# A change to a kernel

A Trainium2 kernel in raw Bass. Each change is traced through the code before it is run; then its result is given, and at the end why.

## The inputs

From the reference program:

~~~python
kernel_name = 'mk_gnn_preln_d2_gnn_r8_84fc8e'
~~~

The reference program's inputs, by name, type and shape:

~~~text
x: float32 [6250, 128]
src: int32 [200000]
dst: int32 [200000]
edge_attr_128: float32 [200000, 128]
L0_gnn_W_msg: float32 [256, 128]
L0_gnn_b_msg: float32 [128]
L0_gnn_W_upd: float32 [256, 128]
L0_gnn_b_upd: float32 [128]
L0_gnn_gamma: float32 [128]
L0_gnn_beta: float32 [128]
L1_gnn_W1: float32 [128, 16]
L1_gnn_b1: float32 [16]
L1_gnn_W2: float32 [16, 128]
L1_gnn_b2: float32 [128]
~~~

## The kernel

This version passes the check below. Parts that the changes do not touch are left out, as marked.

~~~python
import concourse.bass as bass
from concourse import mybir
from contextlib import ExitStack
F32 = mybir.dt.float32
I32 = mybir.dt.int32
F16 = mybir.dt.float16
BF16 = mybir.dt.bfloat16
FP8 = mybir.dt.float8e4
U8 = mybir.dt.uint8
ALU = mybir.AluOpType
ACT = mybir.ActivationFunctionType
AX = mybir.AxisListType
# ... lines 13 to 21 left out
def gnn_kernel(nc, x, pairs, samples, src_l, dst_l, firsts, edges_T, W_msg, b_msg, W_upd, b_upd, gamma, beta, W1, b1, W2,
# ... lines 23 to 26 left out
    NT = -(-N // P)
    FULL = N // P
    TAIL = N - FULL * P
    NG = TILES // GT
# ... lines 31 to 38 left out
    WINDOWS = P // SUB
    PAIRS = WINDOWS // 2
# ... lines 41 to 57 left out
    assert D == P and 0 < LAST <= TILES and NT % 2 == 1 and NT % BT == 0 and PAIRS == NG and BT <= 2 * GT
    assert SP_ * SAMPLES * STRIDE == E and LG < NG and len(LAST_GROUPS) > NG - SG
    ctx = ExitStack()
    with ctx:
# ... lines 62 to 124 left out
        cell_hot = sb("cell_hot", [P, HB, WK, CELLS], BF16)
        low_hot = sb("low_hot", [P, HB, WK, P], BF16)
        over_junk = sb("over_junk", [P, 2, CELLS], BF16)
        tally = sb("tally", [P, 2, 2, PAIRS])
        tallies = sb("tallies", [P, 2, PAIRS])
# ... lines 130 to 195 left out
        is_high, is_below = (in_columns[:, u * SAMPLES * HIGHS:(u + 1) * SAMPLES * HIGHS]
                             .rearrange("p (n h) -> p n h", h=HIGHS) for u in range(2))
        AT_LOW = 2 * SAMPLES * HIGHS
        is_less = in_columns[:, AT_LOW:AT_LOW + SAMPLES * LOWS].rearrange("p (n l) -> p n l", l=LOWS)
        all_ones = in_columns[:, AT_LOW + SAMPLES * LOWS:AT_LOW + (SAMPLES + 1) * LOWS]
        assert LOWS <= SAMPLES and P + 7 * SAMPLES <= NT * HID and AT_LOW + (SAMPLES + 1) * LOWS <= HB * WK * CELLS
        def tiles_of(u):
            return slice(u * GT, min(u * GT + GT, NT))
        def width_of(u):
            return min(GT, NT - u * GT)
        def batch_of(u):
            return (u * GT + width_of(u) - 1) // BT
        def in_sem(name):
            return [sem(f"{name}{q}") for q in range(2)]
        src_in, dst_in, keys_in = in_sem("src_in"), in_sem("dst_in"), in_sem("keys_in")
        group_in = [sem(f"group{n}_in") for n in range(NG)]
        edges_in = [sem(f"edges{c}_in") for c in range(NS)]
        cells_stored = in_sem("cells_stored")
        (products, joined, msgs_ready, hot_ready, scattered, sum_added, cell_hots, half_done, pair_copied, columns,
         counted, tallied) = (sem("m_" + n) for n in (
             "products", "joined", "msgs_ready", "hot_ready", "scattered", "sum_added", "cell_hots", "half_done",
             "pair_copied", "columns", "counted", "tallied"))
        deg_dve, deg_act, u_dve, u_act, u_pe, z_steps, z_split, z_added, low_summed = (sem(n) for n in (
            "degree_vector", "degree_scalar", "update_vector", "update_scalar", "update_tensor", "z_steps", "z_split",
            "z_added", "low_blocks_summed"))
        columns_in, cols_done, cols_read, cols_added = (sem("columns_" + n) for n in (
            "loaded", "summed", "read", "added"))
        late_dve, late_act, late_pe, spare_used, finals, finals_in, wide_set, wide_in = (sem(n) for n in (
            "late_vector", "late_scalar", "late_tensor", "spare_used", "last_columns_summed", "last_columns_loaded",
            "wide_w2_cleared", "wide_w2_loaded"))
        LOW = 400
        COLUMNS = 12
        DEG_DVE, U_DVE, U_ACT, U_PE = 4, 12, 5, 3
        SLOTS = 4
        hot_apart = sem("m_hot_distances")
        FIRST_HOTS = NG
        def over_iterations(eng, emit):
            for k in range(NT):
                emit(k, k % 2, k // 2)
        def is_last(k):
            return isinstance(k, int) and k >= NT - 1
        def groups_of(k):
# ... lines 238 to 249 stand in the diff
            return None if is_last(k) else (k + 1, 1 - q, i + q, 0)
        def has_degree(k):
            return not is_first(k, 1) and not (isinstance(k, int) and k > NT)
        def has_update(k):
            return not is_first(k, 2) and not (isinstance(k, int) and k > NT + 1)
        def has_end(k):
            return not is_first(k, 3)
        def step_of(s, per, m, n):
            return s, m * per + n
        def window_base_of(m):
            return node_base[:, bass.ds(m, 1)]
        assert NT - FULL == 1 and QUADS * QT == FULL and BAND <= QT
        in_spare = spare[:, :].bitcast(FP8)
        LAST_QUAD = QUADS - 2
        def rows_of(quad):
            return quad * QT + QT - 1 + BAND
        batches = {}
        for quad in range(LAST_QUAD):
            rows = rows_of(quad)
            for j in range(3):
                lo, hi = rows * j // 3, rows * (j + 1) // 3
                mid = min(lo + COLS, hi)
                for n, d0, d1 in ((6, lo, mid), (7, mid, hi)):
                    if d1 > d0:
                        assert d1 - d0 <= COLS
                        batches[quad * QT + QT + 4 + j, n] = (len(batches), quad, d0, d1)
        def batches_until(k):
            return sum(b <= k for b, _ in batches)
        LATE = NT - LAST_QUAD * QT - QT
        in_h = hT[:, :, :].rearrange("p n f -> p (n f)").bitcast(FP8)
        in_sums = aggT[:, :].bitcast(FP8)
        H_ROWS = (NT - 2) * P * 4 // (LATE * P)
        SUM_ROWS = NT - 2 - H_ROWS
        def last_block(d, a):
            if d >= NT - 2:
                return cells[:, d % 2, :, :, :].rearrange("p a w d -> p a (w d)")[:, a, :]
            if a < NT - LATE:
                at = d * QT + a - LAST_QUAD * QT
                return in_spare[:, at * P:at * P + P]
            room, row = (in_h, d) if d < H_ROWS else (in_sums, d - H_ROWS)
            at = row * LATE + a - (NT - LATE)
            return room[:, at * P:at * P + P]
# ... lines 292 to 320 left out
        class Chain:
            def __init__(self, eng, s):
                self.eng, self.s, self.n = eng, s, 0
            def __call__(self, ins):
                self.n += 1
                ins.then_inc(self.s, 1)
                self.eng.wait_ge(self.s, self.n)
        with nc.Block() as block:
            @block.sync
            def _(sp):
                def load_rows(k, q):
                    sp.dma_start(src_rows[:, q, :], src_l[bass.ds(k, 1), :, :].rearrange("a p t -> p (a t)"))\
                      .then_inc(src_in[q], 16)
                    sp.dma_start(dst_rows[:, q, :], dst_l[bass.ds(k, 1), :, :].rearrange("a p t -> p (a t)"))\
                      .then_inc(dst_in[q], 16)
                def load_edges(k, c):
                    n = sum(groups_of(k)[c * SG:(c + 1) * SG]) * P
                    sp.dma_start(edge_in[:, c * SG * GT * P:c * SG * GT * P + n],
                                 edges_T[:, bass.ds(k * (TILES * P) + c * SG * GT * P, n)]).then_inc(edges_in[c], 16)
                def load_keys(k, q, windows):
                    for w in windows:
                        s = sp.value_load(window_starts[0:1, bass.ds(k * WINDOWS + w, 1)], min_val=0,
                                          max_val=E - WEDGES)
                        sp.dma_start(keys[:, q, w, :, :].rearrange("p j c -> p (j c)"),
                                     pairs[bass.ds(s, WEDGES), :].rearrange("(p j) c -> p (j c)", p=P))\
                          .then_inc(keys_in[q], 16)
                def store_cells(k, q):
                    sp.wait_ge(pair_copied, k * PAIRS + PAIRS)
                    sp.sem_inc(stood, 1)
                    sp.dma_start(adjacency[bass.ds(k, 1), :, :].rearrange("a p n -> (a p) n"),
                                 cells[:, q, :, :, :].rearrange("p a w d -> p (a w d)").bitcast(U8))\
                      .then_inc(cells_stored[q], 16)
                def emit(k, q, i):
                    if not is_last(k):
                        if k:
                            sp.wait_ge(joined, k * NG)
                            sp.sem_inc(stood, 1)
                            load_rows(k + 1, 1 - q)
                        at_least(sp, cell_hots, k * WINDOWS)
                        sp.sem_inc(stood, 1)
                    if 0 < k < NT - 1:
                        store_cells(k - 1, 1 - q)
# ... lines 363 to 373 stand in the diff
                            load_wide()
                def wait_stored(tiles):
                    for u in range(2):
                        sp.wait_ge(cells_stored[u], 16 * ((tiles + 1 - u) // 2))
                def load_columns(quad):
                    rows = rows_of(quad)
                    wait_stored(rows)
                    at_least(sp, cols_done, batches_until(quad * QT + QT + 3))
                    sp.dma_start(in_spare[:, 0:rows * QT * P].bitcast(U8).rearrange("p (d n) -> p d n", d=rows),
                                 adjacency[0:rows, :, quad * QT * P:(quad + 1) * QT * P].rearrange("d p n -> p d n"))\
                      .then_inc(columns_in, 16)
                def load_wide():
                    sp.wait_ge(wide_set, 1)
                    for t in range(QT):
                        sp.dma_start(w2_wide[t * HID:(t + 1) * HID, t * D:(t + 1) * D], W2).then_inc(wide_in, 16)
                        sp.dma_start(w2_wide[WIDE:WIDE + 1, t * D:(t + 1) * D], b2.unsqueeze(0)).then_inc(wide_in, 16)
                def load_last_columns():
                    wait_stored(NT - 2)
                    sp.wait_ge(*step_of(u_pe, U_PE, NT - 3, 1))
                    for room, d0, d1 in ((in_h, 0, H_ROWS), (in_sums, H_ROWS, NT - 2)):
                        n = (d1 - d0) * LATE * P
                        sp.dma_start(room[:, 0:n].bitcast(U8).rearrange("p (d n) -> p d n", d=d1 - d0),
                                     adjacency[d0:d1, :, (NT - LATE) * P:NT * P].rearrange("d p n -> p d n"))\
                          .then_inc(finals_in, 16)
                def load_row(t):
                    u = t % SLOTS_2
                    if t == 2:
                        sp.wait_ge(joined, (NT - 1) * NG + LG)
                    if t == 7:
                        sp.wait_ge(half_done, NT * WINDOWS)
                    if t == 8:
                        sp.wait_ge(scattered, (NT - 1) * NG + LG)
                    if t == 9:
                        sp.wait_ge(late_pe, 2)
                    if t == 10:
                        sp.wait_ge(spare_used, 1)
                    if t == 14:
                        sp.wait_ge(finals, len(final_banks))
                    if t >= SLOTS_2:
                        sp.wait_ge(sums_done, step_of_tile[t - SLOTS_2] + 1)
                    sp.dma_start(slots[u].bitcast(U8), adjacency[t:t + 1, :, :].rearrange("a p n -> (a p) n"))\
                      .then_inc(row_in[u], 16)
# ... lines 416 to 447 left out
                load_keys(0, 0, range(WINDOWS))
# ... lines 449 to 481 left out
            def _(dve):
                def begin():
# ... lines 484 to 488 left out
                    dve.memset(neg_exact[:, :], -EXACT)
                    dve.memset(tallies[:, :, :], 0.0).then_inc(tallied, 1)
                    dve.memset(w2_wide[:, :], 0.0).then_inc(wide_set, 1)
                    dve.memset(parts[0][:, :, 0:SPLIT], 0.0)
                    dve.memset(parts[0][:, :, SPLIT:SPLIT + 1], 1.0).then_inc(s_vc, 1)
                    set_iota()
                    statistics(0)
                    statistics(1)
                    scale(0)
                    scale(1)
                    statistics(2)
                    scale(2)
                    statistics(3)
                    scale(3)
                    split_samples()
                    for u in range(NU):
                        add_row(u)
                        if u in (1, 3, 5):
                            statistics(4 + u // 2)
                            scale(4 + u // 2)
                        if u == 2:
                            compare_highs()
                        if u == 4:
                            compare_lows()
                        if u == 6:
                            set_bases()
                            for m in range(4):
                                find_columns(0, 0, 0, m)
                            count_covered(0)
                        if u == 9:
                            set_starts()
                        if u in (8, 10):
                            statistics_x((u - 8) // 2)
                        if u == 11:
                            scale_x(0)
                    dve.wait_ge(s_pc, 4)
                    for n in range(NG + SG + 1):
                        if n >= 2 * SG and n % SG == 0:
                            add_sums(0, n // SG - 2)
                        if n + 1 < NG:
                            scale_x(n + 1)
                        if n + 2 < NG:
# ... lines 531 to 536 stand in the diff
                    for t in range(BT):
                        last = dve.bn_stats(stats[:, b, t, :], column_of(x_sb, b * BT + t))
                    last.then_inc(y_stats, 1)
                    dve.wait_ge(y_stats, b + 1)
                    for t in range(BT):
                        last = dve.bn_aggr(moments[:, b, t, :], stats[:, b, t, :])
                    last.then_inc(y_moments, 1)
                def scale(b):
                    dve.wait_ge(y_roots, b + 1)
                    dve.reciprocal(scales[:, b, :], roots[:, b, :]).then_inc(y_inverse, 1)
                    dve.wait_ge(y_inverse, b + 1)
                    dve.scalar_tensor_tensor(shifts[:, b, :], moments[:, b, :, 0], -1.0, scales[:, b, :], ALU.mult,
                                             ALU.mult).then_inc(y_scales, 1)
                def add_row(u):
                    dve.wait_ge(y_products, u + 1)
                    if u >= YB:
                        dve.wait_ge(y_stored[u % YB], 16 * (u // YB))
                    if u == 0:
                        dve.wait_ge(s_wm, 16 * 3)
                    w = width_of(u)
                    dve.tensor_tensor(y_rows[u % YB][:, 0:w, :], y_acc[u % 2][:, 0:w * D]
                                      .rearrange("p (t f) -> p t f", f=D), over(bm_sb[:, :], w), ALU.add)\
                       .then_inc(y_added, 1)
                def moments_of_x(n):
                    return stats[:, n % NB, 0:GT, :], moments[:, n % NB, 0:GT, :]
                def statistics_x(n):
                    of, to = moments_of_x(n)
                    dve.wait_ge(group_in[n], 16 * GT)
                    if n < NB:
                        dve.wait_ge(y_scales, n + 1)
                    else:
                        dve.wait_ge(x_scaled, n - NB + 1)
                    for t in range(GT):
                        last = dve.bn_stats(of[:, t, :], gathered[n][:, t, :])
                    last.then_inc(x_stats, 1)
                    dve.wait_ge(x_stats, n + 1)
                    for t in range(GT):
                        last = dve.bn_aggr(to[:, t, :], of[:, t, :])
                    last.then_inc(x_moments, 1)
                def scale_x(n):
                    dve.wait_ge(x_rooted, n + 1)
                    at_least(dve, x_normal, n - 1)
# ... lines 579 to 623 left out
                def find_columns(k, q, i, m):
                    d, inside = key_tmp[:, 0, :, :], key_tmp[:, 1, :, :]
                    tile = cell_of[:, q, :, :].bitcast(I32)
                    loc = dst_loc[:, q, :]
                    if m == 0:
                        dve.wait_ge(dst_in[q], i * 16 + 16)
                        if k >= 2:
                            dve.wait_ge(hot_ready, (k - 1) * NG)
                        ins = dve.tensor_tensor(loc.rearrange("p (s t) -> p s t", s=NS),
                                                dst_rows[:, q, :].rearrange("p (s t) -> p s t", s=NS),
                                                wide(firsts_f[:, bass.ds(k, 1), :].rearrange("p a s -> p (a s)"),
                                                     SG * GT), ALU.subtract)
                    elif m not in (4, 6):
                        dve.wait_ge(columns, k * COLUMNS + m)
                    if m == 1:
                        ins = dve.tensor_scalar(inside_span[:, :], loc, 0.0, None, ALU.is_ge)
                    if m == 2:
                        ins = dve.scalar_tensor_tensor(inside_span[:, :], loc, float(SPAN), inside_span[:, :],
                                                       ALU.is_lt, ALU.mult)
                    if m == 3:
                        ins = dve.scalar_tensor_tensor(inside_span[:, :], dst_rows[:, q, :], lag_base[:, bass.ds(k, 1)],
                                                       inside_span[:, :], ALU.is_ge, ALU.mult)
                    if m == 4:
                        dve.wait_ge(keys_in[q], i * 16 * WINDOWS + 16 * WINDOWS)
                        ins = dve.tensor_scalar(d, keys[:, q, :, :, 0], window_base_of(k), None, ALU.subtract)
                    if m == 5:
                        ins = dve.tensor_tensor(d, d, window_base[:, :, :], ALU.subtract)
                    if m == 6:
                        ins = dve.tensor_scalar(tile, keys[:, q, :, :, 1], 7, None, ALU.logical_shift_right)
                    if m == 7:
                        ins = dve.tensor_scalar(inside, d, 1.0, None, ALU.is_ge)
                    if m == 8:
                        ins = dve.scalar_tensor_tensor(inside, d, float(SUB + 1), inside, ALU.is_lt, ALU.mult)
                    if m == 9:
                        ins = dve.scalar_tensor_tensor(d, tile, float(SUB), d, ALU.mult, ALU.add)
                    if m == 10:
                        ins = dve.scalar_tensor_tensor(key_low[:, q, :, :], tile, float(-P), keys[:, q, :, :, 1], ALU.mult,
                                                       ALU.add)
                    if m == 11:
                        ins = dve.tensor_tensor(cell_of[:, q, :, :], d, inside, ALU.mult)
                    ins.then_inc(columns, 1)
                def count_covered(k):
                    dve.wait_ge(columns, k * COLUMNS + 4)
                    dve.tensor_reduce(covered[:, bass.ds(k, 1)], inside_span[:, :], AX.X, ALU.add)
                def next_columns(k, q, i, n, j):
# ... lines 669 to 672 left out
                    for m in steps.get((n, j), ()):
                        find_columns(k + 1, 1 - q, i + q, m)
# ... lines 675 to 681 left out
                def one_hots(k, q, w):
                    at_least(dve, half_done, k * WINDOWS + (w + 1 - HB))
                    for t in range(WK):
                        dve.tensor_scalar(cell_hot[:, w % HB, t, :], cell_key[:, :], cell_of[:, q, w, t:t + 1], None,
                                          ALU.is_equal)
                    for t in range(WK):
                        last = dve.tensor_scalar(low_hot[:, w % HB, t, :], iota_b[:, :], key_low[:, q, w, t:t + 1], None,
                                                 ALU.is_equal)
                    last.then_inc(cell_hots, 1)
# ... lines 691 to 702 left out
                def add_tally(k, q):
                    dve.wait_ge(pair_copied, k * PAIRS + PAIRS)
# ... lines 705 to 707 left out
                def degree(k, n, j):
                    m = k - 1
                    if not has_degree(k):
# ... lines 711 to 790 left out
                    if step == 2:
                        dve.tensor_tensor(z_rest[:, :], z, to[0], ALU.subtract).then_inc(z_steps, 1)
                    if step == 3:
                        dve.tensor_copy(to[1], z_rest[:, :]).then_inc(z_steps, 1)
                    if step == 4:
                        dve.tensor_tensor(to[2], z_rest[:, :], to[1], ALU.subtract).then_inc(z_split, 1)
                        dve.wait_ge(low_summed, m + 1)
                        dve.sem_inc(stood, 1)
                        dve.tensor_tensor(column_of(conv, m), column_of(conv, m), z, ALU.add).then_inc(z_added, 1)
                def read_batch(at):
                    if at not in batches:
                        return
                    b, quad, d0, d1 = batches[at]
                    dve.wait_ge(cols_done, b + 1)
                    at_least(dve, cols_added, b - 1)
                    dve.tensor_reduce(col_sums[:, b % 2, 0:d1 - d0, :], by_part(upd, d1 - d0), AX.X, ALU.add)\
                       .then_inc(cols_read, 1)
                def add_batch(at):
                    if at not in batches:
                        return
                    b, quad, d0, d1 = batches[at]
                    dve.wait_ge(cols_read, b + 1)
                    at_least(dve, cols_added, b)
                    dve.wait_ge(z_added, d1)
                    dve.sem_inc(stood, 1)
                    dve.tensor_tensor(conv[:, d0:d1, :], conv[:, d0:d1, :], col_sums[:, b % 2, 0:d1 - d0, :], ALU.add)\
                       .then_inc(cols_added, 1)
                def by_part(b, rows):
                    return b[:, 0:rows * SPLIT].rearrange("p (t c f) -> p t f c", c=PARTS, f=HID)
                def column_batches(k, n, j):
                    if (n, j) == (7, 3):
                        read_batch((k, 6))
                    if (n, j) == (0, 1):
                        add_batch((k - 1, 6))
                    if (n, j) == (0, 3):
                        read_batch((k - 1, 7))
                    if (n, j) == (1, 2):
                        add_batch((k - 1, 7))
                def between(k, q, i, n, j):
                    sums(k, n, j)
                    degree(k, n, j)
                    update(k, n, j)
# ... lines 833 to 856 stand in the diff
                    nodes = slice(NT - 2, NT)
                    add_sums(NT - 1, NS - 1)
                    dve.wait_ge(counted, NT)
                    dve.tensor_scalar(late[:, 0:1], upd[:, LOW + SPLIT:LOW + SPLIT + 1], 1.0, None, ALU.max)\
                       .then_inc(late_dve, 1)
                    dve.tensor_scalar(late[:, 2:3], upd[:, LOW + SPLIT:LOW + SPLIT + 1], 1.0, None, ALU.add)\
                       .then_inc(late_dve, 1)
                    dve.tensor_reduce(column_of(conv, NT - 1), upd[:, LOW:LOW + SPLIT]
                                      .rearrange("p (c f) -> p f c", c=PARTS), AX.X, ALU.add).then_inc(low_summed, 1)
                    dve.wait_ge(late_dve, 1)
                    dve.reciprocal(late[:, 1:2], late[:, 0:1]).then_inc(late_dve, 1)
                    dve.wait_ge(late_pe, 2)
                    dve.wait_ge(*step_of(deg_dve, DEG_DVE, NT - 2, 3))
                    dve.wait_ge(late_dve, 3)
                    for t in pair:
                        dve.scalar_tensor_tensor(u_late[:, t, :], in_bank[:, t, 0:D], (ud, late)[t][:, 1:2],
                                                 h_late[:, t, :], ALU.mult, ALU.add).then_inc(late_dve, 1)
                    for t in pair:
                        dve.wait_ge(late_dve, 4 + t)
                        dve.bn_stats(stats_late[:, t, 0, :], u_late[:, t, :]).then_inc(late_dve, 1)
                    for t in pair:
                        dve.wait_ge(late_dve, 6 + t)
                        dve.bn_aggr(moments_late[:, 0, t, :], stats_late[:, t, 0, :]).then_inc(late_dve, 1)
                    dve.wait_ge(deg_act, NT)
                    dve.reciprocal(dinv[:, NT - 1:NT], root_deg[:, NT - 1:NT]).then_inc(late_dve, 1)
                    for t in pair:
                        dve.wait_ge(late_dve, 8 + t)
                        dve.scalar_tensor_tensor(u_late[:, t, :], u_late[:, t, :], moments_late[:, 0, t, 0:1],
                                                 gm_sb[:, :], ALU.subtract, ALU.mult).then_inc(late_dve, 1)
                    dve.wait_ge(late_act, 2)
                    dve.reciprocal(late[:, 6:8], late[:, 4:6]).then_inc(late_dve, 1)
                    dve.wait_ge(late_dve, 13)
                    for t in pair:
                        dve.scalar_tensor_tensor(u_late[:, t, :], u_late[:, t, :], late[:, 6 + t:7 + t],
                                                 in_bank[:, t, 2 * D:3 * D], ALU.mult, ALU.add).then_inc(late_dve, 1)
                    for t in pair:
                        m = NT - 2 + t
                        dve.wait_ge(late_dve, 14 + t)
                        dve.scalar_tensor_tensor(x_sb[:, m, :], u_late[:, t, :], 0.0, x_sb[:, m, :], ALU.max, ALU.add)\
                           .then_inc(late_dve, 1)
                    for t in pair:
                        dve.wait_ge(late_dve, 16 + t)
# ... lines 899 to 990 left out
            def _(act):
# ... lines 992 to 1058 left out
                def edge_hots(k, q, i, n):
                    c = groups_of(k)[n]
                    at_least(act, scattered, k * NG + (n + 1 - HB))
                    act.wait_ge(columns, k * COLUMNS + 1)
# ... lines 1063 to 1070 left out
                def copy_pair(k, q, i, p):
# ... lines 1072 to 1082 left out
                    at_least(act, pair_copied, k * PAIRS + p)
                    act.activation(over_junk[:, :, :], pair, ACT.Relu, bias=neg_exact[:, 0:1],
                                   accum_out=tally[:, q, 1, p:p + 1]).then_inc(pair_copied, 1)
                def degree(k, n):
                    m = k - 1
                    if has_degree(k) and n == 3:
                        act.wait_ge(*step_of(deg_dve, DEG_DVE, m, 2))
                        act.activation(root_deg[:, m:m + 1], ud[:, 2:3], ACT.Sqrt).then_inc(deg_act, 1)
                def update(k, n):
# ... lines 1092 to 1097 left out
                    if n == 3:
                        act.wait_ge(*step_of(u_pe, U_PE, m, 1))
                        act.wait_ge(*step_of(deg_dve, DEG_DVE, m, 3))
                        if has_degree(k):
# ... lines 1102 to 1113 left out
                def emit(k, q, i):
                    for n, c in enumerate(groups_of(k)):
                        if c and k:
                            messages(k, n, c)
                        ahead = after(k, q, i, n)
                        if ahead and ahead[0]:
                            edge_hots(*ahead)
# ... lines 1121 to 1129 left out
                act.wait_ge(pair_copied, NT * PAIRS)
# ... lines 1131 to 1134 left out
                act.activation(late[:, 4:6], moments_late[:, 0, :, 1], ACT.Sqrt, bias=eps[:, 0:1]).then_inc(late_act, 1)
                act.wait_ge(late_dve, 21)
                act.activation(late[:, 8:10], moments_late[:, 1, :, 1], ACT.Sqrt, bias=eps[:, 0:1]).then_inc(late_act, 1)
                act.wait_ge(late_dve, 23)
                for t in range(2):
                    last = act.activation(h2_late[:, t, :], x_sb[:, NT - 2 + t, :], ACT.Relu, bias=late[:, 12 + t:13 + t],
                                          scale=late[:, 10 + t:11 + t])
                last.then_inc(late_act, 1)
                act.wait_ge(late_pe, 3)
                act.copy(h2t_late[:, :, :], cell_banks[0][:, :, 3 * D:4 * D]).then_inc(late_act, 1)
                for s, (first, tiles) in enumerate(STEPS):
                    act.wait_ge(rows_turned, s + 1)
                    at_least(act, row_products, s - 1)
                    act.copy(row_T[:, s % 2, :], turn_bank[0:WIDE + 1, s % 2 * P:s % 2 * P + P]).then_inc(rows_copied, 1)
                    act.wait_ge(out_ready, s + 1)
                    whole = tiles if first + tiles < NT else tiles - 1
                    act.dma_start(out[first * P:(first + whole) * P, :].rearrange("(t p) f -> p t f", p=P),
                                  x_sb[:, first:first + whole, :]).then_inc(out_stored, 16)
                act.dma_start(out[FULL * P:N, :], x_sb[0:TAIL, FULL, :]).then_inc(out_stored, 16)
                act.wait_ge(out_stored, 16 * (len(STEPS) + 1))
            @block.tensor
            def _(pe):
                def turn(u):
                    pe.wait_ge(h_ready, u + 1)
                    at_least(pe, y_copied, u - 1)
                    for t in range(width_of(u)):
                        last = pe.transpose(y_turn[u % 2][:, t * D:t * D + D], h_rows[u % 3][:, t, :], ident)
                    last.then_inc(y_transposed, 1)
                def multiply(u):
                    pe.wait_ge(y_copied, u + 1)
                    at_least(pe, y_added, u - 1)
                    for t in range(width_of(u)):
                        last = pe.matmul(y_acc[u % 2][:, t * D:t * D + D], hT[:, u * GT + t, :], wm_top[:, :], start=True,
                                         stop=True)
                    last.then_inc(y_products, 1)
                def begin():
                    pe.wait_ge(s_wm, 16 * 3)
                    pe.wait_ge(s_pc, 3)
                    for u in range(NU + 1):
                        if u < NU:
                            turn(u)
                        if u >= 1:
# ... lines 1177 to 1190 stand in the diff
                        pe.matmul(starts_bank[0:HIGHS, 0:LOWS], is_high[:, n, :], is_less[:, n, :], start=n == 0, stop=False)
                        last = pe.matmul(starts_bank[0:HIGHS, 0:LOWS], is_below[:, n, :], all_ones, start=False,
                                         stop=n == SAMPLES - 1)
                    if of[-1] == SAMPLES - 1:
                        last.then_inc(s_sum, 1)
                def turn_x(n):
                    pe.wait_ge(x_normal, n + 1)
                    at_least(pe, x_copied, n)
                    if n == 0:
                        pe.wait_ge(s_start, 1)
                    for t in range(GT):
                        last = pe.transpose(x_turn[:, t * D:t * D + D], gathered[n][:, t, :], ident)
                    last.then_inc(x_turned, 1)
                def join_x(n):
                    pe.wait_ge(x_copied, n + 1)
                    for t in range(GT):
                        pe.matmul(pm[n % 2][:, t * D:t * D + D], xT[n % 3][:, t, :], wm_top[:, :], start=False, stop=False)
                    pe.matmul(pm[n % 2].rearrange("p (t f) -> p t f", f=D), ones_row[:, :], over(bm_sb[0:1, :], GT),
                              start=False, stop=True).then_inc(joined, 1)
                def multiply_edges(k, q, i, n):
                    c = groups_of(k)[n]
                    if n % SG == 0:
                        pe.wait_ge(edges_in[n // SG], k * 16 + 16)
                    at_least(pe, msgs_ready, k * NG + (n - 1))
                    for t in range(c):
                        at = (n * GT + t) * P
                        last = pe.matmul(pm[n % 2][:, t * D:t * D + D], edge_in[:, at:at + P], wm_bot[:, :],
                                         start=t == 0, stop=False)
                    last.then_inc(products, 1)
                def join(k, q, i, n):
                    c = groups_of(k)[n]
                    pe.wait_ge(group_in[n], k * (16 * GT) + 16 * c)
                    pe.matmul(pm[n % 2][:, 0:c * D], ident, gathered[n][:, 0:c, :].rearrange("p t f -> p (t f)"),
                              start=False, stop=True).then_inc(joined, 1)
                def half(k, w):
                    p = w // 2
                    pe.wait_ge(cell_hots, k * WINDOWS + (w + 1))
                    if w % 2 == 0:
                        at_least(pe, pair_copied, k * PAIRS + (p - 1))
                    for t in range(WK):
                        last = pe.matmul(cell_banks[p % 2][:, w % 2, 0:CELLS], low_hot[:, w % HB, t, :],
                                         cell_hot[:, w % HB, t, :], start=t == 0, stop=t == WK - 1)
# ... lines 1233 to 1237 left out
                    pe.wait_ge(msgs_ready, k * NG + (n + 1))
                    pe.wait_ge(hot_ready, k * NG + (n + 1))
                    if n % SG == 0:
                        at_least(pe, sum_added, k * NS + s)
                    for t in range(c):
                        last = pe.matmul(acc[:, 0:SPAN], msgs[:, b, t, :], hot[:, b, t, :],
                                         start=n % SG == 0 and t == 0, stop=ends and t == c - 1)
                    last.then_inc(scattered, 1)
                def degree(k, q, n):
                    m = k - 1
                    if has_degree(k) and n == 1:
                        pe.wait_ge(pair_copied, m * PAIRS + PAIRS)
                        if not is_first(k, 2):
                            pe.wait_ge(*step_of(deg_dve, DEG_DVE, m - 1, 2))
                        if has_end(k):
                            pe.wait_ge(*step_of(u_act, U_ACT, m - 2, 5))
                        if not is_first(k, BAND + 1):
                            pe.wait_ge(z_split, k - BAND)
                        pe.sem_inc(stood, 1)
                        in_tile = cells[:, 1 - q, :, :, :].rearrange("p a w d -> p a (w d)")
                        for a in range(NT):
                            last = pe.matmul(upd[:, LOW:LOW + SPLIT + 1], in_tile[:, a, :], parts[0][:, a, :],
                                             start=a == 0, stop=a == NT - 1)
                        last.then_inc(counted, 1)
                def update(k, n):
                    m = k - 2
                    if n == 0 and has_end(k):
                        pe.wait_ge(*step_of(u_act, U_ACT, m - 1, 4))
                        at_least(pe, cols_read, batches_until(k - 1))
                        pe.transpose(upd[:, 0:D], h2_sb[:, :], ident).then_inc(u_pe, 1)
                    if n == 1 and has_end(k):
                        pe.wait_ge(*step_of(u_act, U_ACT, m - 1, 5))
                        pe.matmul(upd[:, 384:384 + HID], h2t_sb[:, :], w1_sb[:, :], start=True, stop=True)\
                          .then_inc(u_pe, 1)
                    if n == 2 and has_update(k):
                        pe.wait_ge(sum_added, k * NS)
                        if has_end(k):
                            pe.wait_ge(*step_of(u_dve, U_DVE, m - 1, 12))
                        pe.matmul(upd[:, 0:D], aggT[:, m * P:m * P + P], wu_bot[:, :], start=True, stop=True)
                        pe.matmul(upd[:, D:3 * D], hT[:, m, :], wu_cat[:, :, :].rearrange("p a f -> p (a f)"),
                                  start=True, stop=False)
                        pe.matmul(upd[:, D:3 * D], ones_row[:, :], bias_row[:, :, :].rearrange("p a f -> p (a f)"),
                                  start=False, stop=True).then_inc(u_pe, 1)
# ... lines 1281 to 1287 stand in the diff
                        for b, p in pairs_before(k, n):
                            half(b, 2 * p)
                            half(b, 2 * p + 1)
                        if n > 0:
                            if k and groups_of(k)[n - 1]:
                                scatter(k, n - 1)
                        elif k > 1:
                            scatter(k - 1, NG - 1)
                        degree(k, q, n)
                        update(k, n)
                        sum_batch(k, n)
                        if ahead:
                            join(*ahead)
                def sum_batch(k, n):
                    if (k, n) not in batches:
                        return
                    b, quad, d0, d1 = batches[k, n]
                    pe.wait_ge(columns_in, 16 * (quad + 1))
                    if n == 6:
                        pe.wait_ge(*step_of(u_dve, U_DVE, k - 2, 6))
                    at_least(pe, cols_read, b)
                    for d in range(d0, d1):
                        sources = range(max(quad * QT, d - BAND + 1), quad * QT + QT)
                        for a in sources:
                            at = d * QT + a - quad * QT
                            last = pe.matmul(upd[:, (d - d0) * SPLIT:(d - d0 + 1) * SPLIT], in_spare[:, at * P:at * P + P],
                                             parts[0][:, a, 0:SPLIT], start=a == sources[0], stop=a == sources[-1])
                    last.then_inc(cols_done, 1)
                def add_last(b, sources):
                    lo = LAST_QUAD * QT
                    for d in final_rows(b):
                        for a in sources:
                            if a > d - BAND:
                                at = (d - b * COLS) * SPLIT
                                last = pe.matmul(final_banks[b][:, at:at + SPLIT], last_block(d, a), parts[0][:, a, 0:SPLIT],
                                                 start=d == b * COLS and a == lo,
                                                 stop=d == final_rows(b)[-1] and a == NT - 1)
                    return last
                def end_updates():
                    pair = range(2)
                    pe.wait_ge(*step_of(u_act, U_ACT, NT - 3, 4))
                    at_least(pe, cols_read, len(batches))
                    pe.transpose(upd[:, 0:D], h2_sb[:, :], ident).then_inc(u_pe, 1)
                    pe.wait_ge(pair_copied, NT * PAIRS - 1)
# ... lines 1332 to 1725 left out
~~~

## The check

Each version is built for the chip and then run in the instruction-level simulator with its race detector on. The run must end, and the outputs must be finite and agree with the reference within bounds. A version can fail by a data race, a semaphore race, a deadlock, NaN or inf, wrong values, a read of memory that it has not written, or a refusal by the build. The simulator fills memory that was never written with NaN and refuses most reads of bytes that still belong to an earlier tile. The race detector takes semaphore waits and drains, with what follows from them, as order. Queue order serves between TensorE's matmuls and transposes, except in the row-tile case below; on another engine it does not order a compute instruction's write after an earlier compute instruction's read, whatever the distance. It also counts as data races, when nothing orders them, two engines on one PSUM bank and 32-partition quadrant, reads included; two matmuls from different row tiles of one tiling mode into one bank and quadrant; and two Pool instructions in which different Q7 cores both read or both write the same 16 partitions, the cores being counted from each operand's start partition. A wait on an engine's compute instruction covers its earlier compute instructions. Most reads of SBUF or PSUM bytes last written under another tensor's name are refused, padding included.

## Change 1, to the kernel above

~~~diff
--- before.py
+++ after.py
@@ -238,12 +238,22 @@
             if isinstance(k, int) and k >= NT:
                 return [0] * NG
             return LAST_GROUPS + [0] * (NG - LG) if is_last(k) else [GT] * NG
+        FIRST_PAIRS, LATER_PAIRS = 2, 2
+        JOINED_AHEAD = 2
         def pairs_at(k, n):
-            return [n] if k < NT - 1 else [[0, 1], [2, 3], [4], [5], [6], [7], [], []][n]
+            if k < 0:
+                return [(0, p) for p in range(FIRST_PAIRS)]
+            if k == 0:
+                p = FIRST_PAIRS + n
+                return [(0, p)] if p < PAIRS - LATER_PAIRS else []
+            if k == 1:
+                return [[(0, p) for p in range(PAIRS - LATER_PAIRS, PAIRS)], [(1, 0)], [(1, 1), (1, 2)], [(1, 3)],
+                        [(1, 4)], [(1, 5)], [(1, 6)], [(1, 7)]][n]
+            return [(k, p) for p in ([n] if k < NT - 1 else [[0, 1], [2, 3], [4], [5], [6], [7], [], []][n])]
         def pairs_before(k, n):
-            if n == 0:
-                return [(k - 1, PAIRS - 1)] if k else []
-            return [(k, p) for p in pairs_at(k, n - 1)]
+            return pairs_at(k, n - 1) if n else pairs_at(k - 1, NG - 1)
+        def is_joined_ahead(k, n):
+            return k == 1 and n < JOINED_AHEAD
         def after(k, q, i, n):
             if n + 1 < NG:
                 return (k, q, i, n + 1) if groups_of(k)[n + 1] else None
@@ -363,11 +373,13 @@
                     for c in range(NS):
                         if is_last(k):
                             break
-                        if c < 2:
+                        if k and c < 2:
                             load_keys(k + 1, 1 - q, range(c * PAIRS, (c + 1) * PAIRS))
                         sp.wait_ge(products, k * NG + (c + 1) * SG)
                         sp.sem_inc(stood, 1)
                         load_edges(k + 1, c)
+                        if not k and c < 2:
+                            load_keys(1, 1, range(c * PAIRS, (c + 1) * PAIRS))
                         if c == 1 and k % QT == QT - 1 and k > QT:
                             load_columns(k // QT - 1)
                         if c == 1 and k == 2:
@@ -531,6 +543,13 @@
                             statistics_x(n + 2)
                         if n < NG:
                             edge_hots(0, 0, 0, n)
+                        if n == NG - 1:
+                            for m in range(4, COLUMNS):
+                                find_columns(0, 0, 0, m)
+                            dve.wait_ge(columns, COLUMNS)
+                        if n in (NG, NG + 1):
+                            for w in range(n - NG, 2 * FIRST_PAIRS, 2):
+                                one_hots(0, 0, w)
                     dve.wait_ge(s_w, 16 * 9)
                 def statistics(b):
                     dve.wait_ge(s_x[b], 16 if b < NB - 1 else 32)
@@ -833,24 +852,22 @@
                     split_z(k, n, j)
                     column_batches(k, n, j)
                     next_columns(k, q, i, n, j)
-                    if (n, j) == (1, 0) and has_degree(k):
+                    if (n, j) == ((3, 0) if k == 1 else (1, 0)) and has_degree(k):
                         add_tally(k - 1, 1 - q)
                 def emit(k, q, i):
                     dve.wait_ge(columns, k * COLUMNS + COLUMNS)
                     dve.sem_inc(stood, 1)
                     for n in range(NG):
                         between(k, q, i, n, 0)
-                        windows = [2 * p + u for p in pairs_at(k, n) for u in range(2)]
-                        for w in windows[0::2] if len(windows) < 4 else windows[0:2]:
-                            one_hots(k, q, w)
+                        windows = [(b, 2 * p + u) for b, p in pairs_at(k, n) for u in range(2)]
+                        for b, w in windows[0::2] if len(windows) < 4 else windows[0:2]:
+                            one_hots(b, b % 2, w)
                         between(k, q, i, n, 1)
                         between(k, q, i, n, 2)
-                        for w in windows[1::2] if len(windows) < 4 else windows[2:4]:
-                            one_hots(k, q, w)
+                        for b, w in windows[1::2] if len(windows) < 4 else windows[2:4]:
+                            one_hots(b, b % 2, w)
                         between(k, q, i, n, 3)
                 begin()
-                for m in range(4, COLUMNS):
-                    find_columns(0, 0, 0, m)
                 def end_updates():
                     pair = range(2)
                     in_bank = cell_banks[0]
@@ -1177,14 +1194,18 @@
                             multiply(u - 1)
                         if 7 <= u < 10:
                             sum_samples(range((u - 7) * SAMPLES // 3, (u - 6) * SAMPLES // 3))
-                    for n in range(NG + 2):
+                    for n in range(NG + JOINED_AHEAD):
                         if n < NG:
                             turn_x(n)
                             multiply_edges(0, 0, 0, n)
+                        else:
+                            multiply_edges(1, 1, 0, n - NG)
                         if n >= 2:
                             scatter(0, n - 2)
                         if n < NG:
                             join_x(n)
+                        else:
+                            join(1, 1, 0, n - NG)
                 def sum_samples(of):
                     pe.wait_ge(s_less, 4)
                     for n in of:
@@ -1281,7 +1302,7 @@
                 def emit(k, q, i):
                     for n in range(NG):
                         ahead = after(k, q, i, n)
-                        if ahead and not ahead[0]:
+                        if ahead and is_joined_ahead(ahead[0], ahead[3]):
                             ahead = None
                         if ahead:
                             multiply_edges(*ahead)
~~~

### Trace

1. The diff, hunk by hunk.
- Schedule helpers: `pairs_at` now returns (tile, pair) entries. It moves two pairs of tile 0 into the prologue and two into tile 1. `pairs_before` is redefined and `is_joined_ahead` is added.
- SP: for k = 0 `load_keys(1, 1, ...)` moves behind `load_edges`. Touches `keys`, `keys_in`, `edges_in`.
- DVE `begin`: the tile 0 columns m = 4..11 move in at n = NG-1, and `one_hots(0, 0, w)` is added at n = NG and NG+1. Touches `cell_of`, `key_low`, `cell_hot`, `low_hot`, `columns`, `cell_hots`.
- DVE `emit`: `add_tally` for k = 1 moves to (3, 0). Windows carry their tile.
- PE `begin`: groups 0 and 1 of tile 1 are multiplied and joined. Touches `pm`, `edge_in`, `gathered`, `products`, `joined`.
- PE `emit`: the skip test `not ahead[0]` becomes `is_joined_ahead(...)`.

2. Coverage of pairs. NG = PAIRS = 8 is taken from `assert ... PAIRS == NG` and the eight-entry lists. Tile 0: prologue 0, 1; n = 0..3 gives 2..5; k = 1, n = 0 gives 6, 7. Tile 1: n = 1 gives 0; n = 2 gives 1, 2; n = 3..7 gives 3..7. On PE, `pairs_before(0, 0)` calls `pairs_at(-1, 7)` and gives (0,0), (0,1). `pairs_before(1, 0)` gives `pairs_at(0, 7)`: p = 9, empty. `pairs_before(2, 0)` gives (1,7). The last tile's list is unchanged and already ends with pair 7 at n = 5, so each pair of these tiles is consumed once.

3. SP move at k = 0. `keys[:, 1]` is written for the first time there, and tile 1's `find_columns` m = 4 waits `keys_in[1]` at 16 * WINDOWS. The loads wait for products 2 and 4, which PE `begin` supplies. Nothing in that chain needs tile 1's keys, so it closes.

4. Columns in `begin`. m = 0..3 run at u = 6, leaving `columns` at 4. The new loop runs 4..11, m = 4 waits `keys_in[0]`, and m = 5 waits columns 5. At m = 11 the count is 12, and `dve.wait_ge(columns, COLUMNS)` guards the new one-hot reads. The old trailing loop is removed, so the count at `emit(0)` is still 12.

5. Order of the prologue one-hots. `for w in range(n - NG, 2 * FIRST_PAIRS, 2)` gives w = 0, 2 at n = 8 and w = 1, 3 at n = 9. Each call increments `cell_hots` once, so the counts are w0: 1, w2: 2, w1: 3, w3: 4. Does PE wait by window number? `pe.wait_ge(cell_hots, k * WINDOWS + (w + 1))` in `half(0, 1)` waits for 2. That value is reached by window 2, while slot 1 % HB is still to be written by window 1. Does another wait cover it? PE `begin` last waits on `hot_ready` 8 (an n = 7 product of DVE) and on `sum_added`. By `at_least(pe, sum_added, k * NS + s)` the last group needs at most `add_sums(0, NS-2)`. With SG = 2, NS = 4 that sits at DVE n = 8, ahead of that trip's one-hots. Nothing printed orders window 1's writes before `half(0, 1)`. This is a data race on `cell_hot`/`low_hot`, subject to HB, whose value is not printed.

6. PE prologue for tile 1. n = 8: `multiply_edges(1, 1, 0, 0)` waits `edges_in[0]` at 32 and `msgs_ready` at 7, then writes `pm[0]`. `join` waits `group_in[0]` at 16*GT + 16*GT. n = 9 does the same for `pm[1]` with msgs_ready 8. SP's `load_edges(1, 0)` needs products 2, already there, and `load_rows(1, 1)` has no wait at k = 0. The gather's own waits are left out. No cycle is visible. After `begin`, products and joined both stand at 10; `pm[0]` and `pm[1]` hold tile 1's groups 0 and 1 for ACT.

7. PE `emit` at k = 0. `after(0, 0, 0, 0)` returns (0, 0, 0, 1). The old test `not ahead[0]` was true for tile 0 and cleared it, because `begin` had already joined all of tile 0. The new test is `k == 1 and n < JOINED_AHEAD` with k = 0: False. So `ahead` stays, and `multiply_edges(0, 0, 0, 1)` is issued a second time. The same holds for n = 1..6. At n = 7 ahead is (1, 1, 0, 0) and is cleared; at k = 1, n = 0 it is (1, 1, 0, 1), cleared. Only tile 1's two groups are covered by the new test; tile 0's seven are repeated.

8. What the repeat at n = 0 touches. Its wait is `at_least(pe, msgs_ready, 0 * NG + 0)`, nothing. It writes `pm[1]` with `start=t == 0`, right after `join(1, 1, 0, 1)` left tile 1's group there. ACT's messages for (1, 1) must read that bank. Its body is unseen, but `if c and k: messages(k, n, c)` places it in ACT's k = 1 iteration, and PE waits for no `msgs_ready` above 8 in between. The PE write of the repeat at n = 6, also into `pm[1]`, and the ACT read of that bank are unordered. The Trainium skill's PSUM page says two engines on one bank and quadrant at once is a collision error and asks for a semaphore guard per bank.

9. The repeat at n = 1 is `multiply_edges(0, 0, 0, 2)`. With SG = 2 it waits `edges_in[1]` at only 16, which the tile 0 load met long ago. SP has issued `load_edges(1, 1)` after products reached 4, and that DMA writes the bytes the matmuls read from `edge_in`. PE's `begin` waits only for chunk 0's second load (32), so chunk 1 is a DMA write against a PE read without order. `join(0, 0, 0, 2)` likewise waits only the first tile's count of `group_in[2]`, so tile 1's gather into `gathered[2]` has no order against it if that gather was released by joined 3.

10. Would this hang first? The repeats wait for msgs_ready at most 6 and for first-tile counts, all already reached. The extra `products` and `joined` increments only release waiters early: `joined` is 10 after `begin` and 17 after k = 0. Hence races and spoiled sums rather than a stop. Values would also be wrong, since group 1 of tile 1 is overwritten and no `scatter` belongs to the repeats.

11. Remaining places. The move of `add_tally` for k = 1 to (3, 0) suits pairs 6 and 7 being multiplied at PE k = 1, n = 1. Tile 2's columns reuse slot q = 0 after windows 12..15 at k = 1, n = 0. The step table is left out, but the chained `columns` waits cover earlier DVE instructions. No new name needs space.

12. Weighing. The duplicate tile 0 groups follow from printed lines on every schedule and leave unordered accesses to `pm[1]` and `edge_in`. The one-hot order 0, 2, 1, 3 adds another unordered read. Wrong values would come only at the end of the run, behind the detector's report. The forecast is a data race early in iteration 0.

Verdict before the run: it fails with a data race (chance of passing: 3 in 100).

### Result

The version failed with a data race.

~~~text
RaceCondition: Single-core race (core 0)
READ(cell_hot) without proper synchronization with prior op WRITE(cell_hot) which is DVE instruction #270, but this READ is only synchronized with DVE instructions through #269.
Prior Instruction I-18197 : DVE TensorScalarPtr out=[dt.bfloat16@cell_hot_set+1176:[[4704, 128], [1, 392]]] in=[dt.float16@cell_key_set:[[392, 128], [1, 392]], dt.float32@cell_of_set+3:[[96, 128], [1, 1]]] op0=AluOpType.is_equal reverse0=False op1=AluOpType.bypass reverse1=False apply_transpose=False is_tensor_scalar_addr=False is_scalar_tensor_tensor=False is_tensor_tensor_scan=False negate_second_output=False 
Current Instruction I-39558 :  PE Matmult wait:S[m_cell_hots]>=2 out=[dt.float32@cell_banks0_set+512:[[1024, 128], [1, 392]]] in=[dt.bfloat16@cell_hot_set+1176:[[4704, 128], [1, 392]], dt.bfloat16@low_hot_set+384:[[1536, 128], [1, 128]]] start_tensor_calc=True stop_tensor_calc=False tile_size=(128, 128) tile_position=(0, 0) 
~~~

## Trying a fix

Step 5 found this: DVE #270 is window 1's first one-hot, column 1176 its slot in `cell_hot`; `m_cell_hots` >= 2 in `half(0, 1)` reaches only window 2's #269. Windows must count in order. Step 7's repeated tile 0 groups need `is_joined_ahead` true for k == 0.

~~~diff
--- before.py
+++ after.py
@@ -254,5 +254,5 @@
             return pairs_at(k, n - 1) if n else pairs_at(k - 1, NG - 1)
         def is_joined_ahead(k, n):
-            return k == 1 and n < JOINED_AHEAD
+            return k == 0 or (k == 1 and n < JOINED_AHEAD)
         def after(k, q, i, n):
             if n + 1 < NG:
@@ -549,5 +549,5 @@
                             dve.wait_ge(columns, COLUMNS)
                         if n in (NG, NG + 1):
-                            for w in range(n - NG, 2 * FIRST_PAIRS, 2):
+                            for w in range((n - NG) * FIRST_PAIRS, (n - NG + 1) * FIRST_PAIRS):
                                 one_hots(0, 0, w)
                     dve.wait_ge(s_w, 16 * 9)
~~~

Windows 0, 1, 2, 3 now raise `cell_hots` to 1, 2, 3, 4, so each wait of `half` covers its own slot. PE leaves `products` and `joined` at 10 through k = 0, and the next group is (1, 2), giving 11. What remains is unprinted: the ACT order of `copy_pair`, the gathers' waits, and the step table against tile 0's late reads of `cell_of`. These are moderate risks. Chance of passing: 84 in 100.

The patched version passed the check.

The run confirms the patch as a whole: with both hunks in, no race is reported and the outputs agree; it was not run on a chip. The patch cures the printed fault, adds no wait and keeps all that the change moved. The `is_joined_ahead` hunk was not tested alone, so it rests on the printed test. The forecast names left-out `copy_pair` order, gather waits and step table as risks; none showed in the run.

## Why change 1 failed

The deciding rule is in the code: `half` waits for `k * WINDOWS + (w + 1)`, a value made from the window number, while each `one_hots` call adds one, so windows must be built in rising order. Before the change `emit` did so, window 2p and then 2p + 1, one pair at a time. On a chip, where the Trainium skill's architecture overview has engines ordered only by semaphores, PE could read stale or half-written one-hots. The size of that harm is not run.

The trace in hindsight. The forecast of a data race was right. Step 5 decided it, and the message settles its doubt about HB: 4704 / 392 = 12 blocks with WK = 3 make HB = 4.

Step 6 is false in "`load_rows(1, 1)` has no wait at k = 0": that call stands under `if k:`, so `emit` at k = 0 does not issue it; where tile 1's rows are loaded is left out.

Steps 3, 5, 6 and 9 take SG = 2, which is not printed. Step 8 rests on the left-out `messages`.

The second fault, seven repeated tile 0 groups (steps 7 to 10), follows from the printed test. The patched version makes `is_joined_ahead` true for k == 0 and does not have it; its own effect was not run. Step 12 puts it ahead of the one-hot order, but the message names the latter.

To carry over. When producers are reissued in another order, list the counter value after each one and compare it with the consumer's wait for that item. When a skip test is replaced, run the old test's cases through the new one.
